# A change to a kernel

A Trainium2 kernel in raw Bass. Each change is traced through the code before it is run; then its result is given, and at the end why.

## The inputs

From the reference program:

~~~python
kernel_name = 'mk_pixart_resid_d4_seqx_r8_f18e18'
~~~

The reference program's inputs, by name, type and shape:

~~~text
x: float32 [4, 512, 128]
ctx_1024: float32 [4, 77, 128]
condB_pt: float32 [4]
condB_tau: float32 [4]
fside_BxS2_0: float32 [4, 77]
_lenS2: int32 [4]
L0_xcond_W_a: float32 [128, 128]
L0_xcond_W_c: float32 [128, 256]
L0_ffn_gw: float32 [128, 32]
L0_ffn_gb: float32 [32]
L0_ffn_w1: float32 [32, 128, 64]
L0_ffn_b1: float32 [32, 64]
L0_ffn_w3: float32 [32, 128, 64]
L0_ffn_b3: float32 [32, 64]
L0_ffn_w2: float32 [32, 64, 128]
L0_ffn_b2: float32 [32, 128]
L0_ffn_sw1: float32 [128, 128]
L0_ffn_sb1: float32 [128]
L0_ffn_sw3: float32 [128, 128]
L0_ffn_sb3: float32 [128]
L0_ffn_sw2: float32 [128, 128]
L0_ffn_sb2: float32 [128]
L1_xcond_Wq: float32 [128, 128]
L1_xcond_bq: float32 [128]
L1_xcond_Wk: float32 [128, 128]
L1_xcond_bk: float32 [128]
L1_xcond_Wv: float32 [128, 128]
L1_xcond_bv: float32 [128]
L1_xcond_Wo: float32 [128, 128]
L1_xcond_bo: float32 [128]
L1_ffn_router_w: float32 [8, 128]
L1_ffn_w1: float32 [8, 128, 512]
L1_ffn_w2: float32 [8, 512, 128]
L2_xcond_Wq: float32 [128, 128]
L2_xcond_bq: float32 [128]
L2_xcond_Wk: float32 [128, 128]
L2_xcond_bk: float32 [128]
L2_xcond_Wv: float32 [128, 128]
L2_xcond_bv: float32 [128]
L2_xcond_Wo: float32 [128, 128]
L2_xcond_bo: float32 [128]
L2_ffn_controller: float32 [128, 16, 4]
L2_ffn_f1: float32 [128, 16, 4, 64]
L2_ffn_f2: float32 [16, 4, 64, 128]
L2_ffn_bias: float32 [16, 4, 64]
L3_xcond_W_a: float32 [128, 128]
L3_xcond_W_c: float32 [128, 256]
L3_ffn_Wr: float32 [128, 8]
L3_ffn_br: float32 [8]
L3_ffn_ln_g: float32 [128]
L3_ffn_ln_b: float32 [128]
L3_ffn_W1: float32 [8, 128, 512]
L3_ffn_b1: float32 [8, 512]
L3_ffn_W2: float32 [8, 512, 128]
L3_ffn_b2: float32 [8, 128]
~~~

## The kernel

This version passes the check below. Parts that the changes do not touch are left out, as marked.

~~~python
import numpy as np
from collections import namedtuple
from contextlib import ExitStack
import concourse.bass as bass
from concourse import mybir
BATCH, SEQ, D, KEYS = 4, 512, 128, 77
P = 128
TPC = SEQ // P
NT = BATCH * TPC
E0, F0 = 32, 64
K0 = 4
E1, F1 = 8, 512
# ... lines 13 to 20 left out
PARTS = [(0, 1), (2, 3)]
PART_OF = {c: p for p, chunks in enumerate(PARTS) for c in chunks}
MORE = [len(chunks) * SEQ * K0 // (P + 1) for chunks in PARTS]
Group = namedtuple("Group", "part first n experts more")
GROUPS0, PART_BLOCK, PART_GROUPS = [], [0], []
for _p, _more in enumerate(MORE):
    _at = len(GROUPS0)
    GROUPS0 += [Group(_p, PART_BLOCK[_p] + _e, 4, _e, None) for _e in range(0, E0, 4)]
    GROUPS0 += [Group(_p, PART_BLOCK[_p] + E0 + _b, min(4, _more - _b), None, _b) for _b in range(0, _more, 4)]
    PART_BLOCK.append(PART_BLOCK[_p] + E0 + _more)
    PART_GROUPS.append((_at, len(GROUPS0)))
NG0 = len(GROUPS0)
# ... lines 33 to 36 left out
for _g in GROUPS0:
    SILUS.append(SILUS[-1] + (1 if _g.experts is None else 2))
MAX_ROWS = max(4 * max(GROUPS_OF_BLOCKS.values()) * P, GATED_ROWS)
XB_RING0 = 4
LOADED_BEFORE = {3: [len(range(r, NG0, 4)) for r in range(4)]}
LOADED_BEFORE[7] = [n + 4 * len(range(r, GROUPS_OF_BLOCKS[1], 4)) for r, n in enumerate(LOADED_BEFORE[3])]
STORED_BEFORE = {3: [len(range(h, NG0, 2)) for h in range(2)]}
# ... lines 44 to 70 left out
CHOICE_AHEAD = 3
# ... lines 72 to 78 left out
STRIPS, PER_STRIP = 4, HEADS // 4
PIECE = 103
PIECES = 3
KEYS_STRIP = PIECE * PIECES
ROUNDS = [[(0, 0), (1, 0), (2, 0)], [(3, 0), (0, 1), (1, 1)], [(2, 1), (3, 1), (0, 2)], [(1, 2), (2, 2), (3, 2)]]
SPLITS = 3
AUX = SPLITS * PER_STRIP + SPLITS
PREPS = [("KT", 1, 0), ("KT", 2, 0)] + [("aux", 0, c) for c in range(BATCH)]
VALUE_PREPS = {l: [("V", l, i) for i in range(PIECES)] for l in (1, 2)}
# ... lines 88 to 95 stand in the diff
    f32, bf16, i32, u32 = mybir.dt.float32, mybir.dt.bfloat16, mybir.dt.int32, mybir.dt.uint32
    ALU, ACT, AX = mybir.AluOpType, mybir.ActivationFunctionType, mybir.AxisListType.X
    layers = LAYERS[:n_layers]
    ctx = ExitStack()
    with ctx:
        def sb(name, shape, dt=f32):
            return ctx.enter_context(nc.sbuf_tensor(name, shape, dt))
        sems = {}
        def sem(name):
            if name not in sems:
                sems[name] = ctx.enter_context(nc.semaphore(name))
            return sems[name]
# ... lines 108 to 111 left out
        SLOT = [sb(f"SLOT{i}", [P, 4096]) for i in range(4)]
# ... lines 113 to 159 left out
        mv = sb("mv", [P, NORM_BUFFERS, TPC, 2])
        veps = sb("veps", [P, NORM_BUFFERS, TPC])
        rstd = sb("rstd", [P, NORM_BUFFERS, TPC])
        rstd2 = sb("rstd2", [P, TPC])
        mx = sb("mx", [P, TPC, STRIPS, PER_STRIP])
        mx4 = sb("mx4", [P, TPC])
        red = sb("red", [P, HEADS])
        Mk = {l: sb(f"Mk{l}", [P, BK]) for l in (0, 3)}
        Vw = {l: sb(f"Vw{l}", [KEYS, BATCH, P]) for l in (0, 3)}
# ... lines 169 to 175 stand in the diff
        YB = SHARE[:, 3072:4096].rearrange("p (a n) -> p a n", a=2)
        INTER = SHARE[:, 0:4096].rearrange("p (a f n) -> p a f n", a=2, f=4)
        s0 = sb("s0", [P, TPC, E0])
        pr = sb("pr", [P, TPC, 8, 6])
        gs = sb("gs", [P, TPC, 12])
        gk = sb("gk", [P, TPC, 12])
        pen = sb("pen", [P, TPC, 8])
        me = sb("me", [P, TPC, 36])
        mk = sb("mk", [P, TPC, 36])
# ... lines 185 to 209 left out
        bidx = sb("bidx", [P, 40])
        bexp = sb("bexp", [P, 40])
        offs = sb("offs", [P, 2, 40], i32)
        offs4 = sb("offs4", [P, 40], i32)
        slotf = sb("slotf", [P, NT, 2])
        slots = sb("slots", [P, NT, 2], i32)
        slots_in = sb("slots_in", [P, NT, 2], i32)
        block_row_f = sb("block_row_f", [P, 40])
        block_row = sb("block_row", [P, 40], i32)
# ... lines 219 to 238 stand in the diff
        SG = SLOT[3][:, 2048:2560].rearrange("p (a j f) -> p a j f", a=2, f=F0)
        SGT = SLOT[3][:, 2048:2560].rearrange("p (a n) -> p a n", a=2)
        HG = SLOT[3][:, 2560:3072].rearrange("p (a j f) -> p a j f", a=2, f=F0)
        HTG = SLOT[3][:, 3072:3584].rearrange("p (a n) -> p a n", a=2)
        PT = U[0:PIECE, 0:3072].rearrange("p (a i q) -> p a i q", a=2, i=3)
        attT = U[:, 3072:4096].rearrange("p (a q) -> p a q", a=2)
        attU = U[:, 4096:4608]
        inv = U[:, 5120:5248]
        MT = U[:, 4608:5120].bitcast(bf16).rearrange("p (a q) -> p a q", a=2)
        qT = U[:, 5376:6912].rearrange("p (a q) -> p a q", a=3)
        ctx4 = U[:, 6912:6912 + BATCH * KEYS_STRIP].rearrange("p (b k) -> p b k", b=BATCH)
        kbd = {1: U[:, 8148:9384].rearrange("p (b k) -> p b k", b=BATCH), 2: kbd2[:]}
        vbd = {1: U[0:PIECE, 9384:10920].rearrange("p (i b n) -> p i b n", i=PIECES, b=BATCH), 2: vbd2[:]}
        KT = {1: U[:, 10920:11228], 2: U[:, 0:BK]}
        dtmp = U[0:1, 308:308 + 2 * ROWS3].rearrange("p (a n) -> p a n", a=2)
        dtb = U[0:1, 1972:1972 + ROWS3 // 2].bitcast(bf16)
        sc = U[:, 924:1540].rearrange("p (a t k) -> p a t k", a=2, t=TPC)
        eT = U[0:KEYS, 1540:2564].rearrange("p (a n) -> p a n", a=2)
        SELT = U[:, 0:8192].rearrange("p (e g) -> p e g", e=ES)
        BACK = [SLOT[2 + i][:].rearrange("p (g e) -> p g e", e=ES) for i in range(2)]
        LGT = U[:, 8192:8704]
        PERM = U[:, 8704:9216]
        BD = U[:, 9216:10240].rearrange("p (a e g) -> p a e g", a=2, e=ES)
        INN = U[:, 10240:11264].rearrange("p (a i g) -> p a i g", a=2, i=4)
        XA = U[:, 3488:5536].rearrange("p (t n) -> p t n", t=NT)
        XB = U[:, 5536:7584].rearrange("p (r b n) -> p r b n", r=4, b=4)
        XBT = U[:, 7584:9632].rearrange("p (r n) -> p r n", r=4)
        bcmp = U[:, 9632:9952].rearrange("p (b e) -> p b e", e=E1)
        cnt = U[:, 9952:10208].rearrange("p (e n) -> p e n", e=E1)
        zeros = U[:, 3488:3488 + 8 * P]
        UPW = U[:, 10240:10240 + UP_RING * F1].rearrange("p (r n) -> p r n", r=UP_RING)
        b2row = SLOT[1][0:1, 0:E1 * D]
        xs = nc.dram_tensor("rows_in", (ZERO_ROWS, D), f32).ap()
# ... lines 272 to 284 left out
        turn = {}
        fillings = {b: 0 for b in [*range(8), *GROUPS]}
        vacated = {}
        def claim(pe, bank, key):
# ... lines 289 to 292 left out
            turn[key] = (bank_full[bank], bank_free[bank], fillings[bank], PS[bank])
            return PS[bank]
        def claim_group(pe, group, key):
# ... lines 296 to 300 left out
            turn[key] = (group_full[group], group_free[group], fillings[group], None)
        def full(eng, key):
            has, _, n, bank = turn[key]
            eng.wait_ge(has, n)
            return bank
        def drained(eng, key):
            _, left, n, _ = turn[key]
# ... lines 308 to 320 left out
        def _(pe):
# ... lines 322 to 346 left out
            def heads_prep(key, b=7):
# ... lines 348 to 423 left out
            def gates(s):
# ... lines 425 to 433 left out
                def count(c):
# ... lines 435 to 439 left out
                    mm(out_, tri[:], ohg[:, c], stop=False, skip_group_check=True)
                    for t in range(TPC):
                        one = ohg[:, c, t, :]
# ... lines 443 to 449 left out
            def gated_layer(s):
                def shared_up(c):
                    xc = XNT[:, chunk(c)]
                    b = c % 2
                    bank = claim(pe, b, ("A", c))
                    drained(pe, ("xt", 4 * s + c))
                    mm(bank[:], small("sw1"), xc).then_inc(bank_full[b], 1)
                    mm(claim(pe, 2 + b, ("C", c))[:], small("sw3"), xc).then_inc(bank_full[2 + b], 1)
                    bank = claim(pe, 4, ("cwT", c))
                    pe.wait_ge(sem("cw_ready"), c + 1)
                    for t in range(TPC):
                        last = nc.tensor.transpose(bank[0:E0 + 1, tile_(t)], cw[:, c, t, :], ident[:])
                    last.then_inc(bank_full[4], 1)
                def shared_down(c):
                    b = 5 + c % 2
                    bank = claim(pe, b, ("so", c))
                    drained(pe, ("cwT", c))
                    drained(pe, ("C", c))
                    for t in range(TPC):
                        mm(bank[:, tile_(t)], cwT[:, c % 2, tile_(t)], small("b2_0"), stop=False)
                        last = mm(bank[:, tile_(t)], hg[:, c % 2, tile_(t)], small("sw2"), start=False)
                    last.then_inc(bank_full[b], 1)
                def rows_in(G):
                    bank = claim(pe, 7, ("XBG", G))
                    pe.wait_ge(sem(f"rows_loaded_{G % XB_RING0}"), 16 * (G // XB_RING0 + 1))
                    for j in range(GROUPS0[G].n):
                        last = nc.tensor.transpose(bank[:, tile_(j)], XBG[:, G % XB_RING0, j, :], ident[:])
                    last.then_inc(bank_full[7], 1)
                columns = {}
                def load_columns(G):
                    p, _, n, _, more = GROUPS0[G]
                    if more == 0:
                        pe.wait_ge(sem("blocks_ready"), p + 1)
                    _, columns[G] = nc.values_load_multi_w_load_instructions(
                        colg[0:1, p * E0 + more:p * E0 + more + n], engines=[mybir.EngineType.PE], min_val=0,
                        max_val=(E0 - 1) * P,
                        skip_runtime_bounds_check_because="VectorE clamps every column to the last expert's")
                def up(G):
# ... lines 488 to 490 left out
                    _, _, n, experts, _ = GROUPS0[G]
                    if experts is not None:
                        for q in range(2):
                            for w in range(2):
                                for h in range(2):
                                    at = (experts + 2 * q + h) * P + w * F0
                                    last = mm(bank[h * F0:(h + 1) * F0, tile_(2 * w + q)],
                                              SLOT[0][:, at:at + F0], XTG[:, G % XB_RING0, tile_(2 * q + h)])
                    else:
                        for j in range(n):
                            at = bass.ds(columns[G][j], P)
                            mm(bank[:, tile_(j)], ones_b[0:3, :], B13R[:, at], stop=False)
                            last = mm(bank[:, tile_(j)], XTG[:, G % XB_RING0, tile_(j)], SLOT[0][:, at], start=False)
                    last.then_inc(bank_full[b], 1)
                def turn(G):
                    bank = claim(pe, 2, ("HG", G))
                    drained(pe, ("UG", G))
                    for i in range(0, GROUPS0[G].n, 2):
                        n = min(2, GROUPS0[G].n - i)
                        last = nc.tensor.transpose(bank[0:n * F0, (i // 2) * P:(i // 2 + 1) * P],
                                                   HG[:, G % 2, i:i + n, :].rearrange("p j f -> p (j f)"), ident[:])
                    last.then_inc(bank_full[2], 1)
                def down(G):
                    banks = [claim(pe, 3 + i, ("YG", G, i)) for i in range(2)]
                    _, _, n, experts, _ = GROUPS0[G]
                    drained(pe, ("HG" if experts is None else "UG", G))
                    for j in range(n):
                        i, k = j % 2, j // 2
                        w2 = W2B if i else SLOT[1]
                        if experts is None:
                            ins = mm(banks[i][:, tile_(k)], HTG[:, G % 2, tile_(k)], w2[:, bass.ds(columns[G][j], P)])
                        else:
                            half = slice(i * F0, (i + 1) * F0)
# ... lines 524 to 553 stand in the diff
                def logits(c):
                    n = 4 * s + c
                    if l == 1 and c == BATCH - 1:
                        prep_xt(n)
                    bank = claim(pe, logits_bank, ("rl", s, c))
                    if l == 3:
                        mm(bank[:, 0:TPC * E1].rearrange("p (t e) -> p t e", t=TPC), ones_b[0:96, :],
                           rows3[:, BK + 4 * P:ROWS3].unsqueeze(1).to_broadcast([96, TPC, E1]), stop=False)
                    drained(pe, ("xt", n))
# ... lines 563 to 586 left out
            def heads_layer(s, l):
# ... lines 588 to 666 left out
                for c in range(BATCH):
                    more, after = c + 1 < BATCH, c + 2 < BATCH
                    turned = c and (ahead or choice_next and c <= CHOICE_AHEAD)
# ... lines 670 to 719 left out
                    if turned:
# ... lines 721 to 734 left out
                if ahead:
                    for key, b in zip(VALUE_PREPS[2], VALUE_BANKS[2]):
                        heads_prep(key, b)
                    logits(BATCH - 1)
                    count(BATCH - 1)
            def topk_layer(s, l):
                def rows_in(g):
                    bank = claim(pe, 7, ("XB", s, g))
                    pe.wait_ge(sem(f"rows_loaded_{g % 4}"), 16 * (LOADED_BEFORE[s][g % 4] + 4 * (g // 4 + 1)))
                    for j in range(4):
                        last = nc.tensor.transpose(bank[:, tile_(j)], XB[:, g % 4, j, :], ident[:])
                    last.then_inc(bank_full[7], 1)
                def up(b):
                    bank = claim(pe, b % 4, ("HT", s, b))
                    if b % 4 == 0:
                        drained(pe, ("XB", s, b // 4))
                    pe.wait_ge(sem(f"up_copied{s}"), b + 1)
                    for f in range(FC):
                        last = mm(bank[:, tile_(f)], UPW[:, b % UP_RING, tile_(f)], XBT[:, b // 4 % 4, tile_(b % 4)])
                    last.then_inc(bank_full[b % 4], 1)
                def down(b):
# ... lines 756 to 766 left out
                    for f in range(FC):
                        last = mm(bank[:, tile_(b % 4)], HT[:, b % 4, tile_(f)],
                                  SLOT[3][:, bass.ds(columns[b] + f * P, P)], start=f == 0 and l == 1,
# ... lines 770 to 779 left out
                rows_in(0)
                for b in range(BLOCKS[l] + 2):
                    if b < BLOCKS[l]:
                        columns[b] = pe.value_load(offs[0:1, 0, b:b + 1], min_val=0, max_val=(E1 - 1) * F1)
                        up(b)
                    if b % 4 == 1 and b // 4 + 1 < GROUPS_OF_BLOCKS[l]:
                        rows_in(b // 4 + 1)
                    if b >= 2:
                        down(b - 2)
            def choice_layer(s):
# ... lines 790 to 822 left out
                def up(q):
                    b = q % 2
                    bank = claim(pe, b, ("cu", q))
                    for i in range(4):
                        for h in range(2):
                            e = 8 * q + 2 * i + h
                            last = mm(bank[h * FS:(h + 1) * FS, tile_(i)], SLOT[0][:, e * FS:(e + 1) * FS],
                                      SELT[:, e, :])
                    last.then_inc(bank_full[b], 1)
                def down(q):
                    drained(pe, ("cu", q))
                    b = 2 + 2 * (q % 2)
                    banks = [claim(pe, b + h, ("cd", q, h)) for h in range(2)]
                    for i in range(4):
                        for h in range(2):
                            ins = mm(banks[h][:, tile_(i)],
                                     SLOT[1][h * FS:(h + 1) * FS, (4 * q + i) * P:(4 * q + i + 1) * P],
                                     INN[h * FS:(h + 1) * FS, q % 2, i, :])
                            if i == 3:
                                ins.then_inc(bank_full[b + h], 1)
                for q in range(ES // 8):
                    up(q)
                    if q:
                        down(q - 1)
                down(ES // 8 - 1)
# ... lines 848 to 891 left out
        def _(dve):
# ... lines 893 to 898 left out
            def free(ins, key):
                _, left, n, _ = turn[key]
# ... lines 901 to 904 left out
            def constants(step):
                if step == 0:
# ... lines 907 to 914 left out
                if step == 1:
# ... lines 916 to 942 left out
            def combine(s, l, c, part=None):
                nk = CHOICES[l]
                for j in range(TPC * nk * c, TPC * nk * (c + 1)) if part is None else (TPC * nk * c + part,):
# ... lines 946 to 1002 left out
            def row_parts(step):
                if step == 0:
# ... lines 1005 to 1008 left out
                if step == 1:
                    mark(v.tensor_copy(rows3[0:1, :], dtmp[:, 0, :]))
                    mark(v.tensor_tensor(dtmp[:, 1, :], dtmp[:, 0, :], rows3[0:1, :], ALU.subtract))
                if step == 2:
                    mark(v.tensor_copy(dtb, dtmp[:, 1, :]))
                    mark(v.tensor_copy(rows3[32:33, :], dtb))
                if step == 3:
# ... lines 1016 to 1025 left out
            def heads_masks():
                dve.wait_ge(sem("ident_ready"), 2)
                dve.wait_ge(sem("ctx4_ready"), 1)
                by8 = ident[:].rearrange("p (g j d) -> p j g d", g=STRIPS, j=PER_STRIP)
                mark(v.tensor_reduce(stripmask[:], by8, mybir.AxisListType.XY, ALU.add), "stripmask_ready")
                by4 = ident[:].rearrange("p (g a j) -> p j g a", g=STRIPS, j=PER_STRIP)[:, :, :, 0:SPLITS]
                mark(v.tensor_reduce(minus4[:], by4, mybir.AxisListType.XY, ALU.add))
                mark(v.tensor_scalar(minus4[:], minus4[:], -1.0, None, ALU.mult))
                aux = ident[:].rearrange("p (g r) -> p g r", g=STRIPS)[:, :, SPLITS * PER_STRIP:AUX]
                mark(v.tensor_reduce(ones_at[:], aux, mybir.AxisListType.XY, ALU.add))
                mark(v.tensor_copy(onesm[:], ones_at[:].to_broadcast([P, P])))
                mark(v.tensor_copy(identb[:], ident[:]), "masks_ready")
            def heads_prep(key):
# ... lines 1039 to 1054 left out
            def window_layer(s, l):
# ... lines 1056 to 1087 left out
                for i in range(BATCH + (2 if ahead else 1)):
# ... lines 1089 to 1099 left out
                    if ahead and c >= 0:
                        route(c)
                        for step in range(4):
                            choose(c, step)
# ... lines 1104 to 1108 left out
            def window_to_gated(s, masked, normed, add):
# ... lines 1110 to 1122 left out
                for c in range(BATCH):
                    route(c)
                    for step in range(CHOOSE_STEPS):
                        choose(c, step)
# ... lines 1127 to 1138 left out
            def gates(s):
# ... lines 1140 to 1162 left out
                def choose(c, step):
                    if step == 0:
# ... lines 1165 to 1169 left out
                    if step == 1:
# ... lines 1171 to 1179 left out
                    if step == 2:
                        largest4(gs, 8)
                        replaced4(gs, gk)
                    if step == 3:
# ... lines 1184 to 1192 left out
                    if step == 4:
                        largest4(me, E0)
                    if step == 5:
                        replaced4(me, mk)
                        mark(v.tensor_scalar(ohg[:, c], mk[:, :, 0:E0], 8.0, None, ALU.is_equal), "chosen_ready")
# ... lines 1198 to 1208 left out
                def place(p):
                    zeros_n, n = E0 // 2, TPC * len(PARTS[p]) - 1
                    mark(v.tensor_tensor(cntg[:, :, 0:n], carryg[:, p, :].unsqueeze(2).to_broadcast([P, E0, n]),
                                         step128[:, 1:1 + n].unsqueeze(1).to_broadcast([P, E0, n]), ALU.is_gt))
                    mark(v.tensor_reduce(nblkg, cntg[:, :, 0:n], AX, ALU.add))
                    mark(v.tensor_copy(sums[:, 0, zeros_n:zeros_n + E0], nblkg))
                    for i in range(5):
                        a, step = i % 2, 2 ** i
                        mark(v.tensor_tensor(sums[:, 1 - a, zeros_n:zeros_n + E0], sums[:, a, zeros_n:zeros_n + E0],
                                             sums[:, a, zeros_n - step:zeros_n - step + E0], ALU.add))
# ... lines 1219 to 1222 left out
                    for c in PARTS[p]:
# ... lines 1224 to 1227 left out
                        mark(v.tensor_tensor(posg[:, c], posg[:, c], ohg[:, c], ALU.mult))
# ... lines 1229 to 1245 left out
            def gated_layer(s):
                def shared(c):
                    bank = full(dve, ("C", c))
                    drained(dve, ("A", c))
                    if c >= 2:
                        full(dve, ("so", c - 2))
                    free(v.scalar_tensor_tensor(hg[:, c % 2, :], bank[:], small("sb3"), sg, ALU.add, ALU.mult),
                         ("C", c))
                def shared_add(c):
                    bank = full(dve, ("so", c))
                    free(v.tensor_tensor(X[:, 4 * c:4 * c + 4, :], X[:, 4 * c:4 * c + 4, :],
                                         bank[:].rearrange("p (t n) -> p t n", t=TPC), ALU.add), ("so", c))
                def product(G):
                    _, _, n, experts, _ = GROUPS0[G]
# ... lines 1260 to 1262 left out
                    if experts is None:
# ... lines 1264 to 1269 left out
                    for q in range(2):
                        ins = v.scalar_tensor_tensor(HTG[:, a, tile_(q)], bank[:, tile_(2 + q)],
                                                     small("b3_0")[:, experts // 2 + q:experts // 2 + q + 1],
                                                     SGT[:, a, tile_(q)], ALU.add, ALU.mult)
                        mark(ins) if not q else free(ins, ("UG", G))
                def turned(G):
                    bank = full(dve, ("HG", G))
                    if G >= 2:
                        full(dve, ("YG", G - 2, 0))
                        full(dve, ("YG", G - 2, 1))
                    n = GROUPS0[G].n
                    if n % 2:
                        mark(v.tensor_copy(HTG[0:F0, G % 2, P:2 * P], bank[0:F0, P:2 * P]))
                    free(v.tensor_copy(HTG[:, G % 2, 0:n // 2 * P], bank[:, 0:n // 2 * P]), ("HG", G))
                def result(G):
                    bank = full(dve, ("YG", G, 1))
                    if G >= 2:
                        dve.wait_ge(sem(f"rows_stored_{G % 2}"), 16 * (G // 2))
                    n = GROUPS0[G].n // 2
                    view = YB[:, G % 2, :].rearrange("p (k i d) -> p k i d", k=2, i=2)
                    free(v.tensor_copy(view[:, 0:n, 1, :], bank[:, 0:n * P].rearrange("p (k d) -> p k d", k=n)),
                         ("YG", G, 1))
                def keys(l, part):
                    for c in range(2 * part, 2 * part + 2):
                        ins = v.tensor_tensor(kbd[l][:, c, 0:PER_STRIP * KEYS].rearrange("p (j k) -> p j k", j=PER_STRIP),
                                              KT[l][:, c * KEYS:(c + 1) * KEYS].unsqueeze(1)
                                              .to_broadcast([P, PER_STRIP, KEYS]),
                                              stripmask[:].unsqueeze(2).to_broadcast([P, PER_STRIP, KEYS]), ALU.mult)
                        mark(ins, "kbd_ready")
                def gate_values(c):
                    mark(v.tensor_tensor(chosen_g, posg[:, c].unsqueeze(2).to_broadcast([P, TPC, K0, E0]),
                                         slotg_f[:, c, :, 0:K0].unsqueeze(3).to_broadcast([P, TPC, K0, E0]),
                                         ALU.is_equal))
# ... lines 1303 to 1323 stand in the diff
                        keys(*KEYS_AT[G])
                    if G in GATES_AT:
                        gate_values(GATES_AT[G])
                    if ROWS_AT <= G < ROWS_AT + 8:
                        combine_gated(0, 2 * (G - ROWS_AT))
                        combine_gated(0, 2 * (G - ROWS_AT) + 1)
                    if G == ROWS_AT + 8:
# ... lines 1331 to 1336 stand in the diff
                def route(c):
                    bank = full(dve, ("rl", s, c))
                    view = bank[:, 0:TPC * E1].rearrange("p (t e) -> p t e", t=TPC)
                    mark(v.tensor_reduce(mx4[:], view, AX, ALU.max))
                    free(v.tensor_tensor(pb8[:], view, mx4[:].unsqueeze(2).to_broadcast([P, TPC, E1]),
                                         ALU.subtract), ("rl", s, c))
                def spread(ap):
                    return ap.unsqueeze(2).to_broadcast([P, TPC, E1])
                def largest(src, k):
# ... lines 1346 to 1350 left out
                def choose(c, step):
                    if step == 0:
# ... lines 1353 to 1356 left out
                    if step == 1:
                        largest(pb8[:], 0)
                    if step == 2 and nk == 2:
                        mark(v.scalar_tensor_tensor(pb8[:], oh[:, 0], -2.0, pb8[:], ALU.mult, ALU.add))
                        largest(pb8[:], 1)
                    if step == 3:
# ... lines 1363 to 1367 left out
                    if step == 4 and nk == 1:
                        mark(v.tensor_copy(GA[:, 4 * c:4 * c + 4, 0], tv[:, 0, :]))
                    if step == 4 and nk == 2:
# ... lines 1371 to 1401 left out
            def heads_layer(s, l):
# ... lines 1403 to 1457 left out
                def arrive(c, first, n):
                    if after_gated and c < 2:
                        for part in range(first, first + n):
                            combine_gated(c + 2, part)
                for c in range(BATCH):
                    more, after = c + 1 < BATCH, c + 2 < BATCH
                    turned = c and (ahead or choice_next and c <= CHOICE_AHEAD)
# ... lines 1465 to 1491 left out
                    if turned:
# ... lines 1493 to 1504 left out
                    if turned and 4 * (s + 1) + c - 1 in DVE_SCALED:
# ... lines 1506 to 1532 left out
                if ahead:
# ... lines 1534 to 1536 left out
                    for step in range(5):
                        choose(BATCH - 1, step)
                    finish(BATCH - 1)
            def topk_layer(s, l):
# ... lines 1541 to 1577 left out
                def relu(b):
# ... lines 1579 to 1591 left out
                    dve.sem_inc(turn[("HT", s, b)][1], 1)
# ... lines 1593 to 1595 left out
                def up_weight(b):
# ... lines 1597 to 1601 left out
                    v.tensor_copy(UPW[:, b % UP_RING, :], SLOT[2][:, bass.ds(column, F1)])\
                        .then_inc(sem(f"up_copied{s}"), 1)
                place()
                if l == 1:
                    for b in range(UP_RING):
                        up_weight(b)
                    for key in VALUE_PREPS[2]:
                        heads_prep(key)
# ... lines 1610 to 1616 left out
            def choice_layer(s):
# ... lines 1618 to 1633 left out
                def blocks(c):
                    bank = full(dve, ("pt", c))
                    for t in range(TPC):
                        k = c * TPC + t
                        if k >= 2:
                            full(dve, ("sel", *divmod(k - 2, TPC)))
                        ins = v.tensor_tensor(BD[:, t % 2], bank[:, t * ES:(t + 1) * ES].unsqueeze(2)
                                              .to_broadcast([P, ES, GPT]),
                                              gmask[:].unsqueeze(1).to_broadcast([P, ES, GPT]), ALU.mult)
                        if t < TPC - 1:
                            mark(ins, "bd_ready")
                    free(ins, ("pt", c))
                choose(0)
                for c in range(BATCH):
                    blocks(c)
# ... lines 1649 to 1686 left out
                dve.wait_ge(sem("dve_step"), counted["dve_step"])
                v.memset(red[:], 0.0).then_inc(sem("x_final"), 1)
        @block.scalar
        def _(act):
            a = nc.scalar
            def free(ins, key):
                ins.then_inc(turn[key][1], 1)
# ... lines 1694 to 1738 left out
            def gated_layer(s):
                def shared(c):
                    bank = full(act, ("A", c))
                    if c:
                        drained(act, ("C", c - 1))
                    free(a.activation(sg, bank[:], ACT.Silu, bias=small("sb1")), ("A", c))
                    bank = full(act, ("cwT", c))
                    if c >= 2:
                        full(act, ("so", c - 2))
                    free(a.activation(cwT[:, c % 2, :], bank[0:E0 + 1, :], ACT.Copy), ("cwT", c))
                def rows_in(G):
                    bank = full(act, ("XBG", G))
                    if G >= XB_RING0:
                        full(act, ("UG", G - XB_RING0))
                    n = GROUPS0[G].n * P
                    free(a.activation(XTG[:, G % XB_RING0, 0:n], bank[:, 0:n], ACT.Copy), ("XBG", G))
                def silu(G):
                    _, _, n, experts, _ = GROUPS0[G]
                    bank = full(act, ("UG", G))
                    if G >= 2:
                        drained(act, ("UG", G - 2))
                    if experts is None:
                        view = bank.rearrange("p (j h f) -> p j h f", j=4, h=2)[:, 0:n, 0, :]
                        a.activation(SG[:, G % 2, 0:n, :], view, ACT.Silu).then_inc(sem("silu_done"), 1)
                        return
                    for q in range(2):
                        a.activation(SGT[:, G % 2, tile_(q)], bank[:, tile_(q)], ACT.Silu,
                                     bias=small("b1_0")[:, experts // 2 + q:experts // 2 + q + 1])\
                            .then_inc(sem("silu_done"), 1)
                def result(G):
                    bank = full(act, ("YG", G, 0))
                    if G >= 2:
                        act.wait_ge(sem(f"rows_stored_{G % 2}"), 16 * (G // 2))
                    n = -(-GROUPS0[G].n // 2)
# ... lines 1773 to 1789 stand in the diff
            def heads_layer(s, l):
                def maxT(c):
                    bank = full(act, ("mT", s, c))
                    if c >= 2:
                        full(act, ("ST", s, c - 2, 3))
                    free(a.activation(MT[:, c % 2, :], bank.bitcast(bf16)[:, 0:SEQ], ACT.Copy), ("mT", s, c))
                def exps(c, r):
                    k = 4 * c + r
                    full(act, ("ST", s, c, r))
# ... lines 1799 to 1815 left out
                for c in range(BATCH):
                    more, after = c + 1 < BATCH, c + 2 < BATCH
                    turned = c and (ahead or choice_next and c <= CHOICE_AHEAD)
# ... lines 1819 to 1835 left out
                    if turned:
# ... lines 1837 to 1850 left out
            def topk_layer(s, l):
                def rows_in(g):
                    bank = full(act, ("XB", s, g))
                    if g >= 4:
                        full(act, ("HT", s, 4 * (g - 4) + 3))
                    if l == 1:
                        ins = a.activation(XBT[:, g % 4, :], bank[:], ACT.Copy)
                    else:
                        ins = a.activation(XBT[:, g % 4, :], bank[:], ACT.Identity, bias=small("lnb"),
                                           scale=small("lng"))
                    free(ins, ("XB", s, g))
# ... lines 1862 to 1876 left out
                def up_weight(b):
# ... lines 1878 to 1880 left out
                    a.activation(UPW[:, b % UP_RING, :], SLOT[2][:, bass.ds(column, F1)], ACT.Copy)\
# ... lines 1882 to 1888 left out
                rows_in(0)
                if l == 3:
                    up_weight(1)
                for b in range(BLOCKS[l] + 3):
# ... lines 1893 to 1896 left out
                    if b % 4 == 1 and b // 4 + 1 < GROUPS_OF_BLOCKS[l]:
                        rows_in(b // 4 + 1)
# ... lines 1899 to 1955 left out
        def _(pool):
# ... lines 1957 to 2055 left out
                                        piecemask[:].unsqueeze(3).to_broadcast([PIECE, PIECES, PER_STRIP, 2]))
                    mark(ins) if q < TPC - 1 else ins.then_inc(sem("spread_ready"), 1)
            sent = [0]
            def scatter_gated(c, first, count):
                p = PART_OF[c]
                pool.wait_ge(sem("slots_ready1"), c + 1)
                pool.wait_ge(*scaled_rows(4 + c))
                for j in range(first, first + count):
                    t, k = divmod(j, K0)
# ... lines 2065 to 2070 stand in the diff
                                         XR[:, c, t, :], None).then_inc(sem(f"sent_{r}"), 16)
            def gather_gated(c):
                p = PART_OF[c]
                if c == PARTS[p][0]:
                    for i in range(2):
                        pool.wait_ge(sem(f"rows_stored_{i}"), 16 * len(range(i, PART_GROUPS[p][1], 2)))
                for j in range(TPC * K0 * c, TPC * K0 * (c + 1)):
                    t, k = divmod(j, K0)
                    if j >= IN_FLIGHT:
                        i = j - IN_FLIGHT
# ... lines 2081 to 2146 left out
        def _(sp):
# ... lines 2148 to 2154 left out
            if len(layers) > 1:
                sp.wait_ge(sem("zeros_ready"), 1)
                for h, (first, end) in enumerate(((0, ZERO_SPLIT), (ZERO_SPLIT, ZERO_ROWS))):
                    view = xs[first:end, :].rearrange("(p a r) d -> p a (r d)", p=P, r=8)
                    sp.dma_start(view, zeros.unsqueeze(1).to_broadcast([P, (end - first) // (8 * P), 8 * P]))\
                        .then_inc(sem(f"zero_stored{h}"), 16)
                sp.dma_start(SLOT[0][:], w13_in).then_inc(sem("w13_loaded"), 16)
                sp.dma_start(SLOT[1][:], w2_in[0]).then_inc(sem("w2_loaded"), 16)
# ... lines 2163 to 2168 left out
                sp.dma_start(W2B, w2_in[1]).then_inc(sem("w2b_loaded"), 16)
            def move_gated(s):
                def load(G):
                    p, first, n, _, _ = GROUPS0[G]
                    if G == PART_GROUPS[p][0]:
                        sent = (PARTS[p][-1] + 1) * TPC * K0
                        for r in range(IN_FLIGHT):
                            sp.wait_ge(sem(f"sent_{r}"), 16 * len(range(r, sent, IN_FLIGHT)))
                    if G >= XB_RING0:
# ... lines 2178 to 2193 stand in the diff
                    return sp.value_load(block_row[0:1, 4 * g + j:4 * g + j + 1], min_val=0,
                                         max_val=E1 * REGION - P)
                def load(g):
                    if g >= 4:
                        full(sp, ("XB", s, g - 4))
                    for j in range(4):
                        row = first_row(g, j) if g else first_rows[j]
                        sp.dma_start(XB[:, g % 4, j, :], xs[bass.ds(row, P), :])\
                            .then_inc(sem(f"rows_loaded_{g % 4}"), 16)
# ... lines 2203 to 2207 left out
                for g in range(min(4, n_groups)):
                    load(g)
                for g in range(n_groups):
# ... lines 2211 to 2215 left out
                    if g + 4 < n_groups:
                        load(g + 4)
            if len(layers) > 1:
                move_gated(1)
                sp.dma_start(SLOT[2][:], l1w1_in).then_inc(sem("up_loaded1"), 16)
                sp.dma_start(SLOT[3][:], l1w2_in).then_inc(sem("down_loaded1"), 16)
            if len(layers) > 5:
                sp.dma_start(SLOT[0][:], f1_in).then_inc(sem("f1_loaded"), 16)
                sp.dma_start(SLOT[1][:], f2_in).then_inc(sem("f2_loaded"), 16)
            if len(layers) > 3:
                move_rows(3, 1)
            if len(layers) > 7:
# ... lines 2228 to 2230 left out
                sp.dma_start(SLOT[2][:], l3w1_in).then_inc(sem("up_loaded3"), 16)
                full(sp, ("in", BATCH - 1, TPC - 1))
                sp.dma_start(SLOT[3][:], l3w2_in).then_inc(sem("down_loaded3"), 16)
# ... lines 2234 to 2242 left out
def layout(a):
# ... lines 2244 to 2281 left out
    def up(w):
        return w.transpose(1, 0, 2).reshape(P, -1)
    def down(w):
        return w.reshape(-1, P, D).transpose(1, 0, 2).reshape(P, -1)
    w2 = a["L0_ffn_w2"].transpose(1, 0, 2).reshape(F0, -1)
    return {
# ... lines 2288 to 2290 left out
        "w13": up(np.concatenate([a["L0_ffn_w1"], a["L0_ffn_w3"]], axis=2)),
        "w2": np.stack([np.concatenate([w2, np.zeros_like(w2)], axis=0), np.concatenate([np.zeros_like(w2), w2], axis=0)]),
        "l1w1": up(a["L1_ffn_w1"]), "l1w2": down(a["L1_ffn_w2"]),
        "f1": a["L2_ffn_f1"].reshape(D, ES * FS), "f2": down(a["L2_ffn_f2"]),
        "l3w1": up(a["L3_ffn_W1"]), "l3w2": down(a["L3_ffn_W2"]),
        "b2row": a["L3_ffn_b2"].reshape(1, E1 * D),
    }
def kernel(**inputs):
# ... lines 2299 to 2306 left out
    result = run_bass_kernel_spmd(nc, [arrays], core_ids=[0])
    return result.results[0]["y"].transpose(1, 0, 2).reshape(BATCH, SEQ, D)
~~~

## The check

Each version is built for the chip and then run in the instruction-level simulator with its race detector on. The run must end, and the outputs must be finite and agree with the reference within bounds. A version can fail by a data race, a semaphore race, a deadlock, NaN or inf, wrong values, a read of memory that it has not written, or a refusal by the build. The simulator fills memory that was never written with NaN and refuses most reads of bytes that still belong to an earlier tile. The race detector takes semaphore waits and drains, with what follows from them, as order. Queue order serves between TensorE's matmuls and transposes, except in the row-tile case below; on another engine it does not order a compute instruction's write after an earlier compute instruction's read, whatever the distance. It also counts as data races, when nothing orders them, two engines on one PSUM bank and 32-partition quadrant, reads included; two matmuls from different row tiles of one tiling mode into one bank and quadrant; and two Pool instructions in which different Q7 cores both read or both write the same 16 partitions, the cores being counted from each operand's start partition. A wait on an engine's compute instruction covers its earlier compute instructions. Most reads of SBUF or PSUM bytes last written under another tensor's name are refused, padding included.

## Change 1, to the kernel above

~~~diff
--- before.py
+++ after.py
@@ -88,8 +88,9 @@
 EARLY_PREPS = PREPS + VALUE_PREPS[1]
 KEYS_AT = {10: (1, 0), 11: (1, 1), 12: (2, 0), 13: (2, 1)}
 GATES_AT = {14: 0, 15: 1, 16: 2, 17: 3}
-ROWS_AT = 24
+ROWS_AT = 18
 IN_FLIGHT = 3
+BURST = 4
 ROWS3 = BK + 4 * P + E1
 def build(nc, x_in, small_in, lens_in, w13_in, w2_in, l1w1_in, l1w2_in, f1_in, f2_in, l3w1_in,
           l3w2_in, b2row_in, out, n_layers=len(LAYERS)):
@@ -169,7 +170,7 @@
         red32 = sb("red32", [P, SEQ // GRP])
         SHARE = sb("SHARE", [P, 4352])
         th = SHARE[:, 2560:3072]
-        cwT = SHARE[0:E0 + 1, 3072:4096].rearrange("p (a n) -> p a n", a=2)
+        cwT = SHARE[0:E0 + 1, 0:1024].rearrange("p (a n) -> p a n", a=2)
         HT = SHARE[:, 0:2048].rearrange("p (a n) -> p a n", a=4)
         XR = SHARE[:, 0:2048].rearrange("p (c t n) -> p c t n", c=BATCH, t=TPC)
         YG = SHARE[:, 2048:3072].rearrange("p (r n) -> p r n", r=RING)
@@ -219,20 +220,20 @@
         U = sb("U", [P, 11840])
         chosen_g = U[:, 11328:11840].rearrange("p (t k e) -> p t k e", t=TPC, k=K0)
         W2B = U[:, 2816:6912]
-        sg = SLOT[2][:, 2048:2560]
-        ohg = SLOT[2][:, 3584:3840].bitcast(bf16).rearrange("p (c t e) -> p c t e", c=BATCH, t=TPC)
+        sg = U[:, 1948:2460]
+        ohg = U[:, 8148:8404].bitcast(bf16).rearrange("p (c t e) -> p c t e", c=BATCH, t=TPC)
         posg = SLOT[3][:, 3584:4096].rearrange("p (c t e) -> p c t e", c=BATCH, t=TPC)
         bias_s = SLOT[2][0:3 * E0, 0:64].bitcast(bf16)
         bias_m = SLOT[2][0:3 * E0, 64:128].bitcast(bf16)
         bias_r = SLOT[2][0:3 * E0, 128:256]
-        cntg = SLOT[2][:, 3840:4096].rearrange("p (e j) -> p e j", e=E0)
+        cntg = U[:, 8460:8716].rearrange("p (e j) -> p e j", e=E0)
         nblkg, baseg, deltag, static_at = [U[:, 11328 + 32 * i:11360 + 32 * i] for i in range(4)]
         static_i = U[:, 11456:11488].bitcast(i32)
         expg = U[0:1, 11488:11520]
         sums = U[:, 11520:11616].rearrange("p (a n) -> p a n", a=2)
         moreg = U[:, 10408:10920].rearrange("p (c t e) -> p c t e", c=BATCH, t=TPC)
         wholeg = U[0:1, 9384:10408].rearrange("p (b e) -> p b e", e=E0)
-        hg = SLOT[2][:, 2560:3584].rearrange("p (a n) -> p a n", a=2)
+        hg = U[:, 924:1948].rearrange("p (a n) -> p a n", a=2)
         XBG = SLOT[2][:, 0:2048].rearrange("p (r b n) -> p r b n", r=XB_RING0, b=4)
         XTG = SLOT[2][:, 2048:4096].rearrange("p (r n) -> p r n", r=XB_RING0)
         B13R = SLOT[3][0:3, 0:2048].bitcast(bf16)
@@ -524,30 +525,35 @@
                             ins = mm(banks[i][:, tile_(k)], HTG[half, G % 2, tile_(k)], w2[half, tile_(experts + j)])
                         if j >= n - 2:
                             ins.then_inc(bank_full[3 + i], 1)
-                for c in range(BATCH):
-                    shared_up(c)
-                    if c:
-                        shared_down(c - 1)
-                shared_down(BATCH - 1)
+                def shared_all():
+                    for c in range(BATCH):
+                        shared_up(c)
+                        if c:
+                            shared_down(c - 1)
+                    shared_down(BATCH - 1)
+                def blocks(first, end):
+                    rows_in(first)
+                    rows_in(first + 1)
+                    for G in range(first, end + 2):
+                        if G < end:
+                            up(G)
+                        if G + 1 < end and GROUPS0[G + 1].experts is None:
+                            load_columns(G + 1)
+                        if first < G <= end and GROUPS0[G - 1].experts is None:
+                            turn(G - 1)
+                        if G + 2 < end:
+                            rows_in(G + 2)
+                        if 1 <= G <= len(EARLY_PREPS):
+                            heads_prep(EARLY_PREPS[G - 1], 5 + G % 2)
+                        if G >= first + 2:
+                            down(G - 2)
                 pe.wait_ge(sem("w13_loaded"), 16)
                 pe.wait_ge(sem("w2_loaded"), 16)
                 pe.wait_ge(sem("w2b_loaded"), 16)
                 pe.wait_ge(sem("bias_loaded"), 16)
-                rows_in(0)
-                rows_in(1)
-                for G in range(NG0 + 2):
-                    if G < NG0:
-                        up(G)
-                    if G + 1 < NG0 and GROUPS0[G + 1].experts is None:
-                        load_columns(G + 1)
-                    if 1 <= G <= NG0 and GROUPS0[G - 1].experts is None:
-                        turn(G - 1)
-                    if G + 2 < NG0:
-                        rows_in(G + 2)
-                    if 1 <= G <= len(EARLY_PREPS):
-                        heads_prep(EARLY_PREPS[G - 1], 5 + G % 2)
-                    if G >= 2:
-                        down(G - 2)
+                blocks(*PART_GROUPS[0])
+                shared_all()
+                blocks(*PART_GROUPS[1])
             def routing(s, l):
                 w = CHOICES[l] * E1
                 logits_bank, count_bank = (7, 7) if l == 1 else (6, 5)
@@ -1303,21 +1309,23 @@
                     mark(v.tensor_tensor(chosen_g, chosen_g,
                                          cw[:, c, :, 0:E0].unsqueeze(2).to_broadcast([P, TPC, K0, E0]), ALU.mult))
                     mark(v.tensor_reduce(GAG[:, 4 * c:4 * c + 4, :], chosen_g, AX, ALU.add))
-                for c in range(BATCH):
-                    shared(c)
-                    if c:
-                        shared_add(c - 1)
-                shared_add(BATCH - 1)
-                for step in range(4):
-                    row_parts(step)
-                heads_masks()
-                for G in range(NG0 + 2):
-                    if 1 <= G <= NG0 and GROUPS0[G - 1].experts is None:
-                        turned(G - 1)
-                    if G < NG0:
-                        product(G)
-                    if G >= 2:
-                        result(G - 2)
+                def shared_all():
+                    for c in range(BATCH):
+                        shared(c)
+                        if c:
+                            shared_add(c - 1)
+                    shared_add(BATCH - 1)
+                def blocks(first, end):
+                    for G in range(first, end + 2):
+                        if first < G <= end and GROUPS0[G - 1].experts is None:
+                            turned(G - 1)
+                        if G < end:
+                            product(G)
+                        if G >= first + 2:
+                            result(G - 2)
+                        if G < end:
+                            between(G)
+                def between(G):
                     if 1 <= G <= len(EARLY_PREPS):
                         heads_prep(EARLY_PREPS[G - 1])
                     if G in KEYS_AT:
@@ -1331,6 +1339,12 @@
                         prep_ln(4 * (s + 1), combined=True)
                     if G == ROWS_AT + 9:
                         scale_ln(4 * (s + 1))
+                for step in range(4):
+                    row_parts(step)
+                heads_masks()
+                blocks(*PART_GROUPS[0])
+                shared_all()
+                blocks(*PART_GROUPS[1])
             def routing(s, l):
                 nk = CHOICES[l]
                 w = nk * E1
@@ -1773,17 +1787,20 @@
                     view = YB[:, G % 2, :].rearrange("p (k i d) -> p k i d", k=2, i=2)
                     free(a.activation(view[:, 0:n, 0, :], bank[:, 0:n * P].rearrange("p (k d) -> p k d", k=n), ACT.Copy),
                          ("YG", G, 0))
+                def blocks(first, end):
+                    rows_in(first)
+                    rows_in(first + 1)
+                    for G in range(first, end + 2):
+                        if G < end:
+                            silu(G)
+                        if G + 2 < end:
+                            rows_in(G + 2)
+                        if G >= first + 2:
+                            result(G - 2)
+                blocks(*PART_GROUPS[0])
                 for c in range(BATCH):
                     shared(c)
-                rows_in(0)
-                rows_in(1)
-                for G in range(NG0 + 2):
-                    if G < NG0:
-                        silu(G)
-                    if G + 2 < NG0:
-                        rows_in(G + 2)
-                    if G >= 2:
-                        result(G - 2)
+                blocks(*PART_GROUPS[1])
             def query(s, l, c):
                 bank = full(act, ("q", s, c))
                 free(a.activation(qT[:, c % 3, :], bank[:], ACT.Identity, bias=small(f"bq{l}")), ("q", s, c))
@@ -2065,6 +2082,10 @@
                     n, r = divmod(sent[0], IN_FLIGHT)
                     if n:
                         pool.wait_ge(sem(f"sent_{r}"), 16 * n)
+                    if sent[0] % BURST == 0:
+                        for i in range(IN_FLIGHT):
+                            if len(range(i, sent[0], IN_FLIGHT)):
+                                pool.wait_ge(sem(f"sent_{i}"), 16 * len(range(i, sent[0], IN_FLIGHT)))
                     sent[0] += 1
                     row = slotg[:, 4 * c + t, k:k + 1].bitcast(u32)
                     g.indirect_dma_start(xs[0:PART_BLOCK[p + 1] * P, :], bass.IndirectOffsetOnAxis(ap=row, axis=0),
@@ -2178,16 +2199,18 @@
                         full(sp, ("XBG", G - XB_RING0))
                     sp.dma_start(XBG[:, G % XB_RING0, 0:n, :], xs_blocks[:, first:first + n, :])\
                         .then_inc(sem(f"rows_loaded_{G % XB_RING0}"), 16)
-                for G in range(XB_RING0):
-                    load(G)
-                for G in range(NG0):
-                    if G + XB_RING0 < NG0:
-                        load(G + XB_RING0)
+                def store(G):
                     for i in range(2):
                         drained(sp, ("YG", G, i))
                     _, first, n, _, _ = GROUPS0[G]
                     sp.dma_start(ys_blocks[:, first:first + n, :], YB[:, G % 2, 0:n * P].rearrange("p (b d) -> p b d", d=D))\
                         .then_inc(sem(f"rows_stored_{G % 2}"), 16)
+                for first, end in PART_GROUPS:
+                    for G in range(first, end + 7):
+                        if G < end:
+                            load(G)
+                        if first <= G - 7:
+                            store(G - 7)
             def move_rows(s, l):
                 n_groups = GROUPS_OF_BLOCKS[l]
                 def first_row(g, j):
~~~

### Trace

1. Hunks in order.
 - Constants: `ROWS_AT` 24 to 18, new `BURST = 4`.
 - `cwT`: from SHARE 3072:4096 to SHARE[0:33, 0:1024].
 - `sg` to U 1948:2460, `ohg` to U 8148:8404, `cntg` to U 8460:8716, `hg` to U 924:1948; all left SLOT[2].
 - PE: blocks of part 0, then the shared expert, then part 1 (banks 0-7).
 - DVE: `row_parts` and `heads_masks` first, then the same split; per-group extras now in `between(G)`, only for G < end.
 - ACT: same split.
 - Pool: a wait on every `sent_i` at each fourth scatter.
 - SP: loads run seven groups ahead of stores, one part at a time.

2. Numbers. MORE = 2·512·4 // 129 = 31 per part. Each part has 8 static and 8 extra groups, so PART_GROUPS is (0,16),(16,32), NG0 = 32, and PART_BLOCK is 0, 63, 126. EARLY_PREPS has 6 + 3 = 9 entries, used at G = 1..9, all in part 0.

3. Are all extras still executed? `between` covers 0..15 and 16..31. Keys are at 10..13 and gates at 14..17. Combines are at 18..25, two each, so 16 = TPC·K0 parts of chunk 0. `prep_ln` is at 26 and `scale_ln` at 27. The old value 24 would have put scale_ln at 33, which is never reached; 18 fits.

4. Can `cwT` overwrite XR chunks 0 and 1 (SHARE 0:1024) while scatters read them? ACT writes cwT after its `blocks(*PART_GROUPS[0])`. That needs `rows_loaded`, whose load(0) waits `sent_r` for sent = 2·16 = 32: counts 11, 11, 10 times 16. Those are all scatters of chunks 0 and 1. Chunks 2 and 3 of XR start at column 1024, outside cwT. XR transposes on PE precede the cwT transposes whose full count ACT awaits. cwT had to leave 3072:4096, since YB there is now in use before the shared expert; YG at 2048:3072 is also clear of it.

5. `hg` and `sg` in U 924:2460. ROWS3 = 308+512+8 = 828, so dtmp is U[0:1, 308:1964] and dtb is 1972:2386: an overlap on partition 0. The row_parts calls now stand before `blocks(*PART_GROUPS[0])` on DVE. ACT's first sg write waits for `("A", 0)`, which PE issues after claiming bank 0 from UG 14, freed by a later DVE product; a wait on that covers the earlier DVE steps. DVE's own hg write comes after waits on PE work that depended on later DVE instructions, so it too is ordered. eT (1540:2564) and sc belong to the attention that precedes the gates. KT[2] is 0:308 and W2B starts at 2816. PT (0:3072) comes with the heads layer.

6. row_parts moving earlier: could its dtmp write hit a PE read of eT? DVE has by then consumed the router logits and counts of all chunks, the last of which PE issues after attention, and matmuls complete in program order. The write of dtmp in step 0 is left out.

7. `ohg` and `cntg` lie in kbd[1], U 8148:9384. Each batch takes 309 columns, 308 of them keys; the spare columns are 8456, 8765, 9074, 9383. ohg ends at 8404, and cntg is 8460:8716, so neither touches a spare column. ohg needs 512 bf16 = 256 words, which fits; cntg needs at most 32·7, in 32·8. Keys overwrite the rest at G = 10, 11. By then place has read both on DVE and PE's counts have been consumed; gate_values reads `posg`, `slotg_f` and `cw`, not ohg. ctx4 ends at 6912 + 1236 = 8148 exactly. wholeg and vbd[1] start at 9384. When the spare columns are cleared is left out.

8. SLOT[2]: XTG 2048:4096 is now written by ACT before the shared expert. Its former tenants sg, hg, ohg and cntg have all moved. The bias views at 0:256 lie in XBG, where load(0) was never behind the shared expert.

9. SP ring, part 0: G = 0..22. load(0..7), then store(0); load(8), store(1); ... load(15), store(8); then stores 9..15. Does result(2) hang? It waits for store(0), which sits behind load(7), which needs XBG 3. PE issues that at G = 1, while down(2) is at G = 4. In general result(G) needs load(G+5), hence XBG G+1, from PE loop G−1, before down(G) in loop G+2. The other direction: rows_in(G+1) needs load(G+1), behind store(G−7), whose down was in loop G−5. No cycle.

10. Boundary. After store(15), load(16) waits for sent = 64 and XBG 12. Must Pool gather first? In the prior order load(16) preceded store(12), while gather(0) needs 16·8 on both `rows_stored`, that is store 15; so all scatters had to precede gathers, and the Pool order is unchanged. DVE at G = 18 waits for gathers that need store(15), which SP issued before load(16). That closes without a cycle.

11. Part 1: load(16..23), then store(16). result(18) waits for 16·9 on rows_stored_0, meaning store(16), behind load(23) and XBG 19, transposed in PE loop 17. Last trip: G = 38 stores 31. Sums per semaphore are unchanged, so LOADED_BEFORE and STORED_BEFORE still hold. The SLOT[2] and SLOT[3] weight loads still follow the drain of YG 31, after gate_values.

12. Bank turns. A and C claim 0..3 after UG, HG and YG 15 are drained; cwT claims 4 after result(15), whose wait, 16·7 on rows_stored_1, is store(13). so claims 5 and 6 after the preps of G ≤ 9. PE, ACT and DVE use the same order: part 0, shared, part 1. Group 15 is turned at G = 16 on both PE and DVE (`first < G <= end`) in the first call, so skipping G = 16 in the second call loses nothing. load_columns covers 8..15 and 24..31, with group 24 waiting for blocks_ready 2. silu_done counts keep G order.

13. Burst wait: at sent 4 the counts are 2, 1, 1 times 16, all already issued, and no further increment is in flight; at sent 0 it skips. The Trainium skill's DMA page (DMA: Bandwidth & Descriptors) says that a full multiple of 16 means landed data and that shared semaphores in flight are the danger. Each `sent_r` still has one DMA in flight.

14. Values: X of chunk 0 gets shared_add before part 1, and the combine at 18..25 follows it with GAG from G = 14; prep_ln at 26 sees the full sum. Order of adding is unchanged. The prior `rows_stored` waits bound YB reuse. scale_ln at 27 may write a row buffer over cwT; its last readers were covered by DVE's `full(dve, ("so", c))`.

15. Weighing. No fault was found. The riskiest new access is ohg and cntg inside kbd[1], where an unseen early writer would race; the printed widths avoid the spare columns, and `KEYS_AT` places the key writes after place. Next is cwT over XR, closed by `sp.wait_ge(sem(f"sent_{r}"), ...)`. The forecast is a pass.

Verdict before the run: it passes the check (chance of passing: 79 in 100).

### Result

The version passed the check. It also gave the right result on a Trainium2 chip.

## Why change 1 passed

A near version failed with a data race:

~~~text
RaceCondition: Single-core race (core 0)
WRITE(U) without proper synchronization with prior op WRITE(U) which is Activation instruction #20, but this WRITE is only synchronized with Activation instructions through #19.
Prior Instruction I-11889 : ACT Activation wait:S[bank_full4]>=2 out=[dt.float32@U_set+2052:[[11840, 77], [1, 512]]] in=[dt.float32@banks_set+1536:[[4096, 77], [1, 512]], 0, 1, 0] func=ActivationFunctionType.Copy  update:S[bank_free3]++1
[cut]
~~~

From that version to this one:

~~~diff
--- before.py
+++ after.py
@@ -227,5 +227,5 @@
         bias_m = SLOT[2][0:3 * E0, 64:128].bitcast(bf16)
         bias_r = SLOT[2][0:3 * E0, 128:256]
-        cntg = U[:, 2460:2716].rearrange("p (e j) -> p e j", e=E0)
+        cntg = U[:, 8460:8716].rearrange("p (e j) -> p e j", e=E0)
         nblkg, baseg, deltag, static_at = [U[:, 11328 + 32 * i:11360 + 32 * i] for i in range(4)]
         static_i = U[:, 11456:11488].bitcast(i32)
~~~

The change moves `cntg` out of SLOT[2] into U, and that view is written early, in `place(p)`, as soon as a part's counts exist. The near version put it at U 2460:2716. `eT = U[0:KEYS, 1540:2564]` has its second half at 2052:2564. The message's prior write is exactly that half: ACT, offset 2052, 77 partitions, 512 columns. It shares columns 2460:2564 with the near `cntg`. The later write is only synchronized through Activation #19, while this one is #20. The message does not name the later instruction; since only `cntg` differs and the race is gone with its move, it is a write of `cntg`, such as DVE's `ALU.is_gt` compare in `place`.

Now `cntg = U[:, 8460:8716]` misses `eT`. It sits inside `kbd[1]`, between `ohg`'s end at 8404 and wholeg at 9384, and misses the spare columns 8456 and 8765. The printed writes of `kbd[1]` itself, `keys(*KEYS_AT[G])` at G = 10 and 11, come later on the same engine.

`sg` and `hg` still lie over `eT`, but are used later: ACT writes `sg` only after `full(act, ("A", c))`, a wait on PE work issued after PE's reads of `eT`, and DVE writes `hg` only after `drained(dve, ("A", c))`, a wait on a later ACT instruction that covers the earlier ones.

The deciding rule, from the check's text and the message: an access is ordered after another engine's write only by waits and drains, with what follows from them, that reach it.

The trace in hindsight. The forecast was right. Step 7 decided it: `cntg` and `ohg` fit in kbd[1] beside the spare columns, and the keys come later. Recounted, its widths and the ring and semaphore counts of steps 9 to 11 hold; Step 5 rested on left-out lines for "eT (1540:2564) and sc belong to the attention that precedes the gates" and for UG 14's bank; `drained(dve, ("A", c))` closes `hg` without the bank, given that the attention comes earlier in ACT's program. The near run shows that `eT` writes are not all ordered before the `cntg` write, a danger no step tested. Step 6 left the dtmp write of step 0 open and step 7 the clearing of the spare columns; the pass settles both for the checker, and the chip result was right.

To carry over. When scratch views are moved into a shared buffer, compare each view's columns with every alias, and take its first write time separately: where its columns overlap an alias still in use, a view written as soon as part of the data is ready needs stronger ordering than neighbours used later.
